# First raw-Bass version of a fused layer norm, single-head attention and LoRA feed-forward kernel, with hand-placed semaphores on five engines and a pipelined batch loop

A Trainium2 kernel in raw Bass, reviewed for correctness before it was run.

## The reference

~~~python
import numpy as np
import jax
import jax.numpy as jnp
def _softmax(x, axis=-1):
    return jax.nn.softmax(x, axis=axis)
def _gelu(x):
    return jax.nn.gelu(x, approximate=True)
def _silu(x):
    return jax.nn.silu(x)
def _sigmoid(x):
    return jax.nn.sigmoid(x)
def _layernorm(x, axis=-1, eps=1e-05):
    m = jnp.mean(x, axis=axis, keepdims=True)
    v = jnp.var(x, axis=axis, keepdims=True)
    return (x - m) / jnp.sqrt(v + eps)
def _scatter_add(tgt, idx, src, axis=0):
    return tgt.at[idx].add(src)
def _segment_sum(src, seg, n):
    return jax.ops.segment_sum(src, seg, n)
kernel_name = 'mk_prb_d1_jaxref_r4_43d43f'
def setup_inputs(seed: int=0):
    np.random.seed(seed)
    _w = jnp.asarray
    def _L0_attn_setup():
        import jax, jax.numpy as jnp
        import numpy as np
        DIM = 256
        B, S = (4, 1024)
        key = jax.random.key(seed)
        ks = jax.random.split(key, 7)
        s = 1.0 / np.sqrt(DIM)
        return {'x': jax.random.normal(ks[0], (B, S, DIM), dtype=jnp.float32), 'wq': jax.random.uniform(ks[1], (DIM, DIM), minval=-s, maxval=s, dtype=jnp.float32), 'bq': jax.random.uniform(ks[2], (DIM,), minval=-s, maxval=s, dtype=jnp.float32), 'wk': jax.random.uniform(ks[3], (DIM, DIM), minval=-s, maxval=s, dtype=jnp.float32), 'bk': jax.random.uniform(ks[4], (DIM,), minval=-s, maxval=s, dtype=jnp.float32), 'wv': jax.random.uniform(ks[5], (DIM, DIM), minval=-s, maxval=s, dtype=jnp.float32), 'bv': jax.random.uniform(ks[6], (DIM,), minval=-s, maxval=s, dtype=jnp.float32)}
    _L0_attn_in = _L0_attn_setup()
    def _L0_ffn_setup():
        import jax, jax.numpy as jnp
        import numpy as np
        ALPHA = 1.0
        key = jax.random.key(seed)
        ks = jax.random.split(key, 7)
        B, S, IN, OUT = (8, 2048, 256, 256)
        RANK, DDIM, UDIM = (4, 100, 50)
        return {'hidden_states': jax.random.normal(ks[0], (B, S, IN), dtype=jnp.float32), 'W': jax.random.normal(ks[1], (OUT, IN), dtype=jnp.float32) * 0.02, 'b': jax.random.normal(ks[2], (OUT,), dtype=jnp.float32) * 0.02, 'lora_down': jax.random.normal(ks[3], (RANK, DDIM), dtype=jnp.float32) * 0.1, 'lora_up': jax.random.normal(ks[4], (UDIM, RANK), dtype=jnp.float32) * 0.1, 'down_aux': jax.random.normal(ks[5], (DDIM, IN), dtype=jnp.float32) * 0.03, 'up_aux': jax.random.normal(ks[6], (OUT, UDIM), dtype=jnp.float32) * 0.03}
    _L0_ffn_in = _L0_ffn_setup()
    _d = {'L0_attn_x': _L0_attn_in['x'], 'L0_attn_wq': _L0_attn_in['wq'], 'L0_attn_bq': _L0_attn_in['bq'], 'L0_attn_wk': _L0_attn_in['wk'], 'L0_attn_bk': _L0_attn_in['bk'], 'L0_attn_wv': _L0_attn_in['wv'], 'L0_attn_bv': _L0_attn_in['bv'], 'L0_ffn_W': _L0_ffn_in['W'], 'L0_ffn_b': _L0_ffn_in['b'], 'L0_ffn_lora_down': _L0_ffn_in['lora_down'], 'L0_ffn_lora_up': _L0_ffn_in['lora_up'], 'L0_ffn_down_aux': _L0_ffn_in['down_aux'], 'L0_ffn_up_aux': _L0_ffn_in['up_aux']}
    _x0 = _d['L0_attn_x']
    _d['L0_attn_x'] = jax.random.normal(jax.random.fold_in(jax.random.key(seed), 1), (8, 1024, 256), dtype=_x0.dtype)
    del _x0
    return _d
def reference(L0_attn_x, L0_attn_wq, L0_attn_bq, L0_attn_wk, L0_attn_bk, L0_attn_wv, L0_attn_bv, L0_ffn_W, L0_ffn_b, L0_ffn_lora_down, L0_ffn_lora_up, L0_ffn_down_aux, L0_ffn_up_aux):
    def _L0_attn_ref(x, wq, bq, wk, bk, wv, bv):
        import jax, jax.numpy as jnp
        import numpy as np
        DIM = 256
        B, S = (4, 1024)
        scale = x.shape[-1] ** (-0.5)
        q = x @ wq.T + bq
        k = x @ wk.T + bk
        v = x @ wv.T + bv
        scores = jnp.einsum('bqd,bkd->bqk', q, k) * scale
        attn = jax.nn.softmax(scores, axis=-1)
        return jnp.einsum('bqk,bkd->bqd', attn, v)
    def _L0_ffn_ref(hidden_states, W, b, lora_down, lora_up, down_aux, up_aux):
        import jax, jax.numpy as jnp
        import numpy as np
        ALPHA = 1.0
        lilora_weight = up_aux @ (lora_up @ (lora_down @ down_aux))
        base = jnp.einsum('bsi,oi->bso', hidden_states, W) + b
        delta = jnp.einsum('bsi,oi->bso', hidden_states, lilora_weight)
        return base + ALPHA * delta
    x = L0_attn_x
    xn = _layernorm(x, axis=-1)
    x = x + _L0_attn_ref(xn, L0_attn_wq, L0_attn_bq, L0_attn_wk, L0_attn_bk, L0_attn_wv, L0_attn_bv) + _L0_ffn_ref(xn, L0_ffn_W, L0_ffn_b, L0_ffn_lora_down, L0_ffn_lora_up, L0_ffn_down_aux, L0_ffn_up_aux)
    return x
_drawn_inputs = setup_inputs
def setup_inputs(seed=0):
    import zlib
    import numpy as np
    out = dict(_drawn_inputs(seed))
    spreads = {}
    factors = {'L0_attn_wq': 4.408,
     'L0_attn_bq': 8.0,
     'L0_attn_wk': 4.331,
     'L0_attn_bk': 64.0,
     'L0_ffn_b': 2.923,
     'L0_ffn_lora_down': 2.965,
     'L0_ffn_lora_up': 3.319,
     'L0_ffn_down_aux': 3.093,
     'L0_ffn_up_aux': 3.071,
     'L0_attn_bv': 3.235}
    for name, (base, spread) in spreads.items():
        noise = np.random.default_rng([zlib.crc32(name.encode()), seed]).standard_normal(out[name].shape)
        drawn = base * np.exp(spread * noise) if base else spread * noise
        out[name] = jnp.asarray(drawn.astype(out[name].dtype))
    for name, factor in factors.items():
        out[name] = (out[name] * factor).astype(out[name].dtype)
    return out
~~~

## The kernel

A first version; none has passed the check yet.

The kernel folds `wq` and `wk` into one matrix, folds the LoRA factors into the feed-forward weight, and keeps all weights in SBUF. Each batch is normalised, transposed and projected, and attention then runs one 128-query tile at a time. Float32r high and low halves keep the products close to fp32. The next batch's load and layer norm are threaded through the current batch's tiles, and finished tiles are stored two at a time. Every cross-engine edge, and the same-engine read-after-write edges, are carried by cumulative semaphore counts.

~~~python
import concourse.bass as bass
from concourse import mybir
from contextlib import ExitStack
def attention_plus_lora_ffn(
    nc: bass.Bass,
    x: bass.AP,
    wq: bass.AP,
    bq: bass.AP,
    wk: bass.AP,
    bk: bass.AP,
    wv: bass.AP,
    bv: bass.AP,
    ffn_w: bass.AP,
    ffn_b: bass.AP,
    lora_down: bass.AP,
    lora_up: bass.AP,
    down_aux: bass.AP,
    up_aux: bass.AP,
    out: bass.AP,
):
    f32 = mybir.dt.float32
    f32r = mybir.dt.float32r
    ALU = mybir.AluOpType
    ACT = mybir.ActivationFunctionType
    AX = mybir.AxisListType
    B, S, D = x.shape
    PT = 128
    TILES = S // PT
    DT = D // PT
    HALF = S // 2
    HT = TILES // 2
    RANK, DDIM = lora_down.shape
    UDIM = lora_up.shape[0]
    SCALE = float(D) ** -0.5
    EPS = 1e-5
    DMA = 16
    x_v = x.rearrange("b (p n) d -> b p (n d)", n=TILES)
    out_v = out.rearrange("b (p n) d -> b p n d", n=TILES)
    def rows(w):
        return w.rearrange("(t p) n -> p t n", p=PT)
    def column(v):
        return v.rearrange("(t p) -> p t", p=PT)
    def row_for_all(v):
        return v.rearrange("(a n) -> a n", a=1).partition_broadcast(PT).rearrange("p a n -> p (a n)")
    ctx = ExitStack()
    with ctx:
        def sb(name, shape, dt=f32):
            return ctx.enter_context(nc.sbuf_tensor(name, shape, dt))
        def bank(name):
            return ctx.enter_context(nc.psum_tensor(name, [PT, 512], f32))
        def sem(name):
            return ctx.enter_context(nc.semaphore(name))
        wq_sb = sb("wq_sb", [PT, DT, D])
        wk_sb = sb("wk_sb", [PT, DT, D])
        wv_sb = sb("wv_sb", [PT, DT, D])
        ffn_w_sb = sb("ffn_w_sb", [PT, DT, D])
        bq_col = sb("bq_col", [PT, DT])
        bk_col = sb("bk_col", [PT, DT])
        bk_wide = sb("bk_wide", [PT, DT, PT])
        bv_all = sb("bv_all", [PT, D])
        ffn_b_all = sb("ffn_b_all", [PT, D])
        bias_all = sb("bias_all", [PT, D])
        lora_down_t = sb("lora_down_t", [DDIM, RANK])
        lora_up_t = sb("lora_up_t", [RANK, UDIM])
        down_aux_sb = sb("down_aux_sb", [DDIM, D])
        up_aux_pad = sb("up_aux_pad", [PT, DT, PT])
        up_aux_t = sb("up_aux_t", [PT, D])
        low_rank = sb("low_rank", [RANK, D])
        mid_rank = sb("mid_rank", [UDIM, D])
        ffn_w_t = sb("ffn_w_t", [PT, DT, D])
        ffn_full_t = sb("ffn_full_t", [PT, DT, D])
        identity = sb("identity", [PT, PT])
        minus_half = sb("minus_half", [PT, TILES])
        a_hi = sb("a_hi", [PT, DT, D], f32r)
        a_lo = sb("a_lo", [PT, DT, D], f32r)
        vf_hi = sb("vf_hi", [PT, DT, 2 * D], f32r)
        vf_lo = sb("vf_lo", [PT, DT, 2 * D], f32r)
        from_bias = sb("from_bias", [PT, D + DT + 1])
        c_row = from_bias[:, 0:D]
        y_bias = from_bias[:, D:D + DT]
        c_const = from_bias[:, D + DT:D + DT + 1]
        x_sb = sb("x_sb", [PT, TILES, D])
        xn = sb("xn", [PT, TILES, D])
        x_bias = sb("x_bias", [PT, TILES, D])
        prod = sb("prod", [PT, TILES, D])
        base = sb("base", [PT, TILES, D])
        stats = sb("stats", [PT, TILES, 6])
        mean_var = sb("mean_var", [PT, TILES, 2])
        var_eps = sb("var_eps", [PT, TILES])
        rstd = sb("rstd", [PT, TILES])
        c_sum = sb("c_sum", [PT, TILES])
        c = sb("c", [PT, TILES])
        xt_hi = sb("xt_hi", [PT, DT, S], f32r)
        xt_lo = sb("xt_lo", [PT, DT, S], f32r)
        yt_hi = sb("yt_hi", [PT, DT, S], f32r)
        yt_lo = sb("yt_lo", [PT, DT, S], f32r)
        v_hl = sb("v_hl", [PT, TILES, 2 * D], f32r)
        p = sb("p", [PT, S])
        pt_hi = sb("pt_hi", [PT, TILES, PT], f32r)
        pt_lo = sb("pt_lo", [PT, TILES, PT], f32r)
        half_max = sb("half_max", [PT, TILES, 2])
        full_max = sb("full_max", [PT, TILES])
        exp_bias = sb("exp_bias", [PT, TILES])
        p_sum = sb("p_sum", [PT, TILES])
        p_sum_inv = sb("p_sum_inv", [PT, TILES])
        with_low = sb("with_low", [PT, 2, D])
        out_sb = sb("out_sb", [PT, TILES, D])
        s_ps = ctx.enter_context(nc.psum_tensor("s_ps", [PT, 2 * 512], f32))
        t_ps = [bank(f"t_ps{h}") for h in range(2)]
        o_ps = [bank(f"o_ps{i}") for i in range(2)]
        g_ps = [bank(f"g_ps{i}") for i in range(2)]
        x0_loaded = [sem(f"x0_loaded{j}") for j in range(4)]
        x_loaded = sem("x_loaded")
        qk_loaded = sem("qk_loaded")
        lora_loaded = sem("lora_loaded")
        vw_loaded = sem("vw_loaded")
        bias_loaded = sem("bias_loaded")
        stored = sem("stored")
        zeroed = sem("zeroed")
        identity_made = sem("identity_made")
        bk_spread = sem("bk_spread")
        bias_made = sem("bias_made")
        a_mm = sem("a_mm")
        from_bias_mm = sem("from_bias_mm")
        weights_mm = sem("weights_mm")
        low_rank_mm = sem("low_rank_mm")
        mid_rank_mm = sem("mid_rank_mm")
        full_mm = sem("full_mm")
        a_hi_made = sem("a_hi_made")
        a_lo_made = sem("a_lo_made")
        from_bias_made = sem("from_bias_made")
        wv_hi_made = sem("wv_hi_made")
        wv_lo_made = sem("wv_lo_made")
        low_rank_made = sem("low_rank_made")
        up_aux_t_made = sem("up_aux_t_made")
        mid_rank_made = sem("mid_rank_made")
        ffn_w_t_made = sem("ffn_w_t_made")
        ffn_full_made = sem("ffn_full_made")
        ffn_hi_made = sem("ffn_hi_made")
        ffn_lo_made = sem("ffn_lo_made")
        stats_made = sem("stats_made")
        mean_var_made = sem("mean_var_made")
        var_eps_made = sem("var_eps_made")
        rstd_made = sem("rstd_made")
        xn_made = sem("xn_made")
        x_bias_made = sem("x_bias_made")
        prod_made = sem("prod_made")
        c_sum_made = sem("c_sum_made")
        c_made = sem("c_made")
        xt_mm = sem("xt_mm")
        xt_hi_made = sem("xt_hi_made")
        xt_lo_made = sem("xt_lo_made")
        yt_mm = sem("yt_mm")
        yt_hi_made = sem("yt_hi_made")
        yt_lo_made = sem("yt_lo_made")
        vf_mm = sem("vf_mm")
        v_hi_made = sem("v_hi_made")
        v_lo_made = sem("v_lo_made")
        base_made = sem("base_made")
        score_mm = sem("score_mm")
        half_max_made = sem("half_max_made")
        full_max_made = sem("full_max_made")
        exp_bias_made = sem("exp_bias_made")
        p_made = sem("p_made")
        pt_mm = sem("pt_mm")
        pt_hi_made = sem("pt_hi_made")
        pt_lo_made = sem("pt_lo_made")
        pv_mm = sem("pv_mm")
        inv_made = sem("inv_made")
        with_low_made = sem("with_low_made")
        out_made = sem("out_made")
        def wait(eng, semaphore, count):
            if isinstance(count, int) and count <= 0:
                return
            eng.wait_ge(semaphore, count)
        XT_GROUPS = [(h, d) for h in range(2) for d in range(DT)]
        xt_bank = [g_ps[0][:, :], g_ps[1][:, :], s_ps[:, 0:512], s_ps[:, 512:1024]]
        NG = len(XT_GROUPS)
        block = ctx.enter_context(nc.Block())
        @block.sync
        def _(sp):
            for j in range(4):
                n = TILES // 4
                sp.dma_start(x_sb[:, j * n:(j + 1) * n, :],
                             x_v[0, :, j * n * D:(j + 1) * n * D].rearrange("p (n d) -> p n d", d=D))\
                  .then_inc(x0_loaded[j], DMA)
            def load(b):
                sp.wait_ge(xn_made, TILES * b)
                sp.wait_ge(x_bias_made, b)
                sp.dma_start(x_sb[:, :, :], x_v[b, :, :].rearrange("p (n d) -> p n d", d=D))\
                  .then_inc(x_loaded, DMA)
            def store(b, j):
                sp.wait_ge(out_made, TILES * b + 2 * j + 2)
                sp.dma_start(out_v[b, :, 2 * j:2 * j + 2, :], out_sb[:, 2 * j:2 * j + 2, :])\
                  .then_inc(stored, DMA)
            load(1)
            with sp.Fori(0, B - 2) as b:
                for j in range(TILES // 2 - 1):
                    store(b, j)
                load(b + 2)
                store(b, TILES // 2 - 1)
            for b in range(B - 2, B):
                for j in range(TILES // 2):
                    store(b, j)
            sp.wait_ge(stored, DMA * B * TILES // 2)
        @block.gpsimd
        def _(pool):
            nc.gpsimd.memset(identity[:, :], 0.0).then_inc(zeroed, 1)
            nc.gpsimd.memset(up_aux_pad[:, :, :], 0.0).then_inc(zeroed, 1)
            nc.gpsimd.memset(minus_half[:, :], -0.5).then_inc(zeroed, 1)
            pool.wait_ge(zeroed, 1)
            nc.gpsimd.affine_select(out=identity[:, :], in_=identity[:, :], compare_op=ALU.not_equal, fill=1.0,
                                    base=0, pattern=[[-1, PT]], channel_multiplier=1).then_inc(identity_made, 1)
            pool.wait_ge(bias_loaded, 2 * DMA)
            nc.gpsimd.tensor_tensor(bias_all[:, :], bv_all[:, :], ffn_b_all[:, :], ALU.add).then_inc(bias_made, 1)
            pool.wait_ge(bias_made, 1)
            pool.wait_ge(zeroed, 3)
            def make_rstd(b):
                pool.wait_ge(mean_var_made, TILES * (b + 1))
                nc.gpsimd.tensor_scalar(var_eps[:, :], mean_var[:, :, 1], 1.0, EPS, ALU.mult, ALU.add)\
                  .then_inc(var_eps_made, 1)
                pool.wait_ge(var_eps_made, b + 1)
                nc.gpsimd.tensor_tensor(rstd[:, :], var_eps[:, :], minus_half[:, :], ALU.pow)\
                  .then_inc(rstd_made, 1)
            def make_x_bias(b):
                wait(pool, base_made, TILES * b)
                nc.gpsimd.tensor_tensor(x_bias[:, :, :], x_sb[:, :, :],
                                        bias_all[:, :].unsqueeze(1).to_broadcast([PT, TILES, D]), ALU.add)\
                  .then_inc(x_bias_made, 1)
            def make_prod(b):
                wait(pool, c_made, b)
                for h in range(2):
                    pool.wait_ge(xn_made, TILES * b + (h + 1) * HT)
                    t = slice(h * HT, (h + 1) * HT)
                    nc.gpsimd.tensor_tensor(prod[:, t, :], xn[:, t, :],
                                            c_row.unsqueeze(1).to_broadcast([PT, HT, D]), ALU.mult)\
                      .then_inc(prod_made, 1)
            for j in range(4):
                pool.wait_ge(x0_loaded[j], DMA)
            make_rstd(0)
            make_x_bias(0)
            pool.wait_ge(from_bias_made, 1)
            make_prod(0)
            with pool.Fori(1, B) as b:
                pool.wait_ge(x_loaded, DMA * b)
                make_x_bias(b)
                make_rstd(b)
                make_prod(b)
        @block.scalar
        def _(act):
            act.dma_start(wq_sb[:, :, :], rows(wq)).then_inc(qk_loaded, DMA)
            act.dma_start(wk_sb[:, :, :], rows(wk)).then_inc(qk_loaded, DMA)
            with nc.allow_non_contiguous_dma(reason="a few hundred words of biases and LoRA factors"):
                act.dma_start(bq_col[:, :], column(bq)).then_inc(qk_loaded, DMA)
                act.dma_start(bk_col[:, :], column(bk)).then_inc(qk_loaded, DMA)
                act.dma_start(lora_down_t[:, :], lora_down.rearrange("r d -> d r")).then_inc(lora_loaded, DMA)
                act.dma_start(lora_up_t[:, :], lora_up.rearrange("u r -> r u")).then_inc(lora_loaded, DMA)
            act.dma_start(down_aux_sb[:, :], down_aux).then_inc(lora_loaded, DMA)
            act.wait_ge(zeroed, 2)
            act.dma_start(up_aux_pad[:, :, 0:UDIM], rows(up_aux)).then_inc(lora_loaded, DMA)
            act.dma_start(wv_sb[:, :, :], rows(wv)).then_inc(vw_loaded, DMA)
            act.dma_start(ffn_w_sb[:, :, :], rows(ffn_w)).then_inc(vw_loaded, DMA)
            act.dma_start(bv_all[:, :], row_for_all(bv)).then_inc(bias_loaded, DMA)
            act.dma_start(ffn_b_all[:, :], row_for_all(ffn_b)).then_inc(bias_loaded, DMA)
            act.wait_ge(a_mm, 1)
            nc.scalar.activation(a_hi[:, :, :], s_ps[:, 0:512].rearrange("p (t n) -> p t n", t=DT),
                                 ACT.Copy, scale=SCALE).then_inc(a_hi_made, 1)
            act.wait_ge(low_rank_mm, 1)
            nc.scalar.activation(low_rank[:, :], o_ps[1][0:RANK, 0:D], ACT.Copy).then_inc(low_rank_made, 1)
            act.wait_ge(mid_rank_mm, 1)
            nc.scalar.activation(mid_rank[:, :], o_ps[1][0:UDIM, D:2 * D], ACT.Copy).then_inc(mid_rank_made, 1)
            act.wait_ge(weights_mm, 1)
            nc.scalar.activation(up_aux_t[:, :], t_ps[1][:, 0:D], ACT.Copy).then_inc(up_aux_t_made, 1)
            act.wait_ge(weights_mm, 2)
            nc.scalar.activation(ffn_w_t[:, :, :], t_ps[0][:, :].rearrange("p (t n) -> p t n", t=DT),
                                 ACT.Copy).then_inc(ffn_w_t_made, 1)
            act.wait_ge(weights_mm, 3)
            nc.scalar.activation(vf_hi[:, :, 0:D], s_ps[:, 512:1024].rearrange("p (t n) -> p t n", t=DT),
                                 ACT.Copy).then_inc(wv_hi_made, 1)
            act.wait_ge(ffn_full_made, 1)
            nc.scalar.activation(vf_hi[:, :, D:2 * D], ffn_full_t[:, :, :], ACT.Copy).then_inc(ffn_hi_made, 1)
            def make_xt_hi(b):
                for g, (h, d) in enumerate(XT_GROUPS):
                    act.wait_ge(xt_mm, NG * b + g + 1)
                    nc.scalar.activation(xt_hi[:, d, h * HALF:(h + 1) * HALF], xt_bank[g], ACT.Copy)\
                      .then_inc(xt_hi_made, 1)
            def make_yt_hi(b):
                for g, (h, d) in enumerate(XT_GROUPS):
                    act.wait_ge(yt_mm, NG * b + g + 1)
                    nc.scalar.activation(yt_hi[:, d, h * HALF:(h + 1) * HALF], g_ps[g % 2][:, :],
                                         ACT.Identity, bias=y_bias[:, d:d + 1]).then_inc(yt_hi_made, 1)
            def make_v_hi(b, n):
                act.wait_ge(vf_mm, TILES * b + n + 1)
                nc.scalar.activation(v_hl[:, n, 0:D], g_ps[n % 2][:, 0:D], ACT.Copy).then_inc(v_hi_made, 1)
            def make_p(b, t):
                act.wait_ge(exp_bias_made, TILES * b + t + 1)
                nc.scalar.activation(p[:, :], s_ps[:, :], ACT.Exp, bias=exp_bias[:, t:t + 1],
                                     accum_out=p_sum[:, t:t + 1]).then_inc(p_made, 1)
            def make_pt_hi(b, t):
                for h in range(2):
                    act.wait_ge(pt_mm, 2 * (TILES * b + t) + h + 1)
                    nc.scalar.activation(pt_hi[:, h * HT:(h + 1) * HT, :],
                                         t_ps[h][:, :].rearrange("p (n q) -> p n q", q=PT), ACT.Copy)\
                      .then_inc(pt_hi_made, 1)
            def batch(b, last):
                make_yt_hi(b)
                make_v_hi(b, 0)
                make_p(b, 0)
                for n in range(1, TILES):
                    make_v_hi(b, n)
                for t in range(TILES):
                    make_pt_hi(b, t)
                    if t + 1 < TILES:
                        make_p(b, t + 1)
                if not last:
                    make_xt_hi(b + 1)
            make_xt_hi(0)
            act.wait_ge(from_bias_made, 1)
            batch(0, last=False)
            with act.Fori(1, B - 1) as b:
                batch(b, last=False)
            batch(B - 1, last=True)
        @block.vector
        def _(dve):
            dve.wait_ge(qk_loaded, 4 * DMA)
            for o in range(DT):
                nc.vector.tensor_copy(bk_wide[:, o, :], bk_col[:, o:o + 1].to_broadcast([PT, PT]))\
                  .then_inc(bk_spread, 1)
            def make_stats(b, tiles):
                for n in tiles:
                    nc.vector.bn_stats(stats[:, n, :], x_sb[:, n, :]).then_inc(stats_made, 1)
            def make_mean_var(b):
                dve.wait_ge(stats_made, TILES * (b + 1))
                for n in range(TILES):
                    nc.vector.bn_aggr(mean_var[:, n, :], stats[:, n, :]).then_inc(mean_var_made, 1)
            def make_xn(b, tiles):
                dve.wait_ge(rstd_made, b + 1)
                wait(dve, xt_mm, NG * b)
                wait(dve, prod_made, 2 * b)
                for n in tiles:
                    nc.vector.tensor_scalar(xn[:, n, :], x_sb[:, n, :], mean_var[:, n, 0:1], rstd[:, n:n + 1],
                                            ALU.subtract, ALU.mult).then_inc(xn_made, 1)
            def make_xt_lo(b, groups):
                for g in groups:
                    h, d = XT_GROUPS[g]
                    dve.wait_ge(xt_hi_made, NG * b + g + 1)
                    t = slice(h * HALF, (h + 1) * HALF)
                    nc.vector.tensor_tensor(xt_lo[:, d, t], xt_bank[g], xt_hi[:, d, t].bitcast(f32),
                                            ALU.subtract).then_inc(xt_lo_made, 1)
            for j in range(4):
                dve.wait_ge(x0_loaded[j], DMA)
                make_stats(0, range(j * TILES // 4, (j + 1) * TILES // 4))
            make_mean_var(0)
            dve.wait_ge(a_hi_made, 1)
            nc.vector.scalar_tensor_tensor(a_lo[:, :, :].rearrange("p t n -> p (t n)"), s_ps[:, 0:512], SCALE,
                                           a_hi[:, :, :].rearrange("p t n -> p (t n)").bitcast(f32),
                                           ALU.mult, ALU.subtract).then_inc(a_lo_made, 1)
            dve.wait_ge(from_bias_mm, 1)
            nc.vector.tensor_scalar(from_bias[:, :], o_ps[0][:, 0:D + DT + 1], SCALE, None, ALU.mult)\
              .then_inc(from_bias_made, 1)
            dve.wait_ge(wv_hi_made, 1)
            nc.vector.tensor_tensor(vf_lo[:, :, 0:D], s_ps[:, 512:1024].rearrange("p (t n) -> p t n", t=DT),
                                    vf_hi[:, :, 0:D].bitcast(f32), ALU.subtract).then_inc(wv_lo_made, 1)
            make_xn(0, range(TILES))
            dve.wait_ge(full_mm, 1)
            dve.wait_ge(ffn_w_t_made, 1)
            nc.vector.tensor_tensor(ffn_full_t[:, :, :], o_ps[1][:, :].rearrange("p (t n) -> p t n", t=DT),
                                    ffn_w_t[:, :, :], ALU.add).then_inc(ffn_full_made, 1)
            dve.wait_ge(ffn_hi_made, 1)
            nc.vector.tensor_tensor(vf_lo[:, :, D:2 * D], ffn_full_t[:, :, :],
                                    vf_hi[:, :, D:2 * D].bitcast(f32), ALU.subtract).then_inc(ffn_lo_made, 1)
            make_xt_lo(0, range(NG))
            dve.wait_ge(from_bias_made, 1)
            def make_c(b, h):
                dve.wait_ge(prod_made, 2 * b + h + 1)
                nc.vector.tensor_reduce(c_sum[:, h * HT:(h + 1) * HT], prod[:, h * HT:(h + 1) * HT, :],
                                        AX.X, ALU.add).then_inc(c_sum_made, 1)
            def add_c_const(b):
                dve.wait_ge(c_sum_made, 2 * b + 2)
                nc.vector.tensor_scalar(c[:, :], c_sum[:, :], c_const, None, ALU.add).then_inc(c_made, 1)
            def make_yt_lo(b, g):
                h, d = XT_GROUPS[g]
                t = slice(h * HALF, (h + 1) * HALF)
                dve.wait_ge(yt_hi_made, NG * b + g + 1)
                nc.vector.scalar_tensor_tensor(yt_lo[:, d, t], g_ps[g % 2][:, :], y_bias[:, d:d + 1],
                                               yt_hi[:, d, t].bitcast(f32), ALU.add, ALU.subtract)\
                  .then_inc(yt_lo_made, 1)
            def make_v_lo_and_base(b, n):
                dve.wait_ge(v_hi_made, TILES * b + n + 1)
                nc.vector.tensor_tensor(v_hl[:, n, D:2 * D], g_ps[n % 2][:, 0:D],
                                        v_hl[:, n, 0:D].bitcast(f32), ALU.subtract).then_inc(v_lo_made, 1)
                if n == 0:
                    dve.wait_ge(x_bias_made, b + 1)
                nc.vector.tensor_tensor(base[:, n, :], g_ps[n % 2][:, D:2 * D], x_bias[:, n, :], ALU.add)\
                  .then_inc(base_made, 1)
            def make_exp_bias(b, t):
                for h in range(2):
                    dve.wait_ge(score_mm, 2 * (TILES * b + t) + h + 1)
                    nc.vector.tensor_reduce(half_max[:, t, h:h + 1], s_ps[:, h * 512:(h + 1) * 512],
                                            AX.X, ALU.max).then_inc(half_max_made, 1)
                dve.wait_ge(half_max_made, 2 * (TILES * b + t) + 2)
                if t == 0:
                    dve.wait_ge(c_made, b + 1)
                nc.vector.scalar_tensor_tensor(full_max[:, t:t + 1], half_max[:, t, 0:1], half_max[:, t, 1:2],
                                               c[:, t:t + 1], ALU.max, ALU.add).then_inc(full_max_made, 1)
                dve.wait_ge(full_max_made, TILES * b + t + 1)
                nc.vector.tensor_tensor(exp_bias[:, t:t + 1], c[:, t:t + 1], full_max[:, t:t + 1], ALU.subtract)\
                  .then_inc(exp_bias_made, 1)
            def make_pt_lo(b, t):
                for h in range(2):
                    dve.wait_ge(pt_hi_made, 2 * (TILES * b + t) + h + 1)
                    n = slice(h * HT, (h + 1) * HT)
                    nc.vector.tensor_tensor(pt_lo[:, n, :], t_ps[h][:, :].rearrange("p (n q) -> p n q", q=PT),
                                            pt_hi[:, n, :].bitcast(f32), ALU.subtract).then_inc(pt_lo_made, 1)
                dve.wait_ge(p_made, TILES * b + t + 1)
                nc.vector.reciprocal(p_sum_inv[:, t:t + 1], p_sum[:, t:t + 1]).then_inc(inv_made, 1)
            def make_out(b, t):
                dve.wait_ge(pv_mm, TILES * b + t + 1)
                dve.wait_ge(inv_made, TILES * b + t + 1)
                nc.vector.scalar_tensor_tensor(with_low[:, t % 2, :], o_ps[t % 2][:, D:2 * D],
                                               p_sum_inv[:, t:t + 1], base[:, t, :], ALU.mult, ALU.add)\
                  .then_inc(with_low_made, 1)
                dve.wait_ge(with_low_made, TILES * b + t + 1)
                wait(dve, stored, DMA * (TILES // 2 * (b - 1) + t // 2 + 1))
                nc.vector.scalar_tensor_tensor(out_sb[:, t, :], o_ps[t % 2][:, 0:D], p_sum_inv[:, t:t + 1],
                                               with_low[:, t % 2, :], ALU.mult, ALU.add).then_inc(out_made, 1)
            def next_layer_norm(b, t):
                if t == 0:
                    dve.wait_ge(x_loaded, DMA * b)
                if t < 3:
                    make_stats(b, [range(0, 3), range(3, 6), range(6, 8)][t])
                elif t == 3:
                    make_mean_var(b)
                elif t < 7:
                    make_xn(b, [range(0, 2), range(2, 5), range(5, 8)][t - 4])
            def batch(b, last):
                make_yt_lo(b, 0)
                make_yt_lo(b, 1)
                make_c(b, 0)
                make_yt_lo(b, 2)
                make_c(b, 1)
                make_yt_lo(b, 3)
                add_c_const(b)
                make_exp_bias(b, 0)
                for n in range(TILES):
                    make_v_lo_and_base(b, n)
                for t in range(TILES):
                    make_pt_lo(b, t)
                    if t + 1 < TILES:
                        make_exp_bias(b, t + 1)
                    elif not last:
                        make_xt_lo(b + 1, range(0, 2))
                    if t > 0:
                        make_out(b, t - 1)
                    if not last:
                        next_layer_norm(b + 1, t)
                if not last:
                    make_xt_lo(b + 1, range(2, NG))
                make_out(b, TILES - 1)
            batch(0, last=False)
            with dve.Fori(1, B - 1) as b:
                batch(b, last=False)
            batch(B - 1, last=True)
        @block.tensor
        def _(pe):
            pe.wait_ge(qk_loaded, 4 * DMA)
            for d in range(DT):
                for o in range(DT):
                    mm = nc.tensor.matmul(s_ps[:, d * D:(d + 1) * D], wq_sb[:, o, d * PT:(d + 1) * PT],
                                          wk_sb[:, o, :], start=(o == 0), stop=(o == DT - 1))
            mm.then_inc(a_mm, 1)
            pe.wait_ge(bk_spread, DT)
            for o in range(DT):
                nc.tensor.matmul(o_ps[0][:, 0:D], bk_wide[:, o, :], wq_sb[:, o, :],
                                 start=(o == 0), stop=(o == DT - 1))
            for d in range(DT):
                for o in range(DT):
                    nc.tensor.matmul(o_ps[0][:, D + d:D + d + 1], wk_sb[:, o, d * PT:(d + 1) * PT],
                                     bq_col[:, o:o + 1], start=(o == 0), stop=(o == DT - 1))
            for o in range(DT):
                mm = nc.tensor.matmul(o_ps[0][:, D + DT:D + DT + 1], bk_wide[:, o, :], bq_col[:, o:o + 1],
                                      start=(o == 0), stop=(o == DT - 1))
            mm.then_inc(from_bias_mm, 1)
            pe.wait_ge(lora_loaded, 4 * DMA)
            nc.tensor.matmul(o_ps[1][0:RANK, 0:D], lora_down_t[:, :], down_aux_sb[:, :],
                             start=True, stop=True).then_inc(low_rank_mm, 1)
            pe.wait_ge(identity_made, 1)
            for o in range(DT):
                mm = nc.tensor.transpose(t_ps[1][:, o * PT:(o + 1) * PT], up_aux_pad[:, o, :], identity[:, :])
            mm.then_inc(weights_mm, 1)
            pe.wait_ge(low_rank_made, 1)
            nc.tensor.matmul(o_ps[1][0:UDIM, D:2 * D], lora_up_t[:, :], low_rank[:, :],
                             start=True, stop=True).then_inc(mid_rank_mm, 1)
            pe.wait_ge(vw_loaded, 2 * DMA)
            for w_sb, w_ps in ((ffn_w_sb, t_ps[0][:, :]), (wv_sb, s_ps[:, 512:1024])):
                for d in range(DT):
                    for o in range(DT):
                        mm = nc.tensor.transpose(w_ps[:, d * D + o * PT:d * D + (o + 1) * PT],
                                                 w_sb[:, o, d * PT:(d + 1) * PT], identity[:, :])
                mm.then_inc(weights_mm, 1)
            pe.wait_ge(mid_rank_made, 1)
            pe.wait_ge(up_aux_t_made, 1)
            for d in range(DT):
                mm = nc.tensor.matmul(o_ps[1][:, d * D:(d + 1) * D], mid_rank[:, d * PT:(d + 1) * PT],
                                      up_aux_t[0:UDIM, :], start=True, stop=True)
            mm.then_inc(full_mm, 1)
            def transpose_x(b):
                wait(pe, base_made, TILES * b)
                for g, (h, d) in enumerate(XT_GROUPS):
                    if d == 0:
                        pe.wait_ge(xn_made, TILES * b + (h + 1) * HT)
                    for n in range(HT):
                        mm = nc.tensor.transpose(xt_bank[g][:, n * PT:(n + 1) * PT],
                                                 xn[:, h * HT + n, d * PT:(d + 1) * PT], identity[:, :])
                    mm.then_inc(xt_mm, 1)
            def split_products(ps, left_hi, left_lo, right_hi, right_lo):
                for d in range(DT):
                    nc.tensor.matmul(ps, left_hi(d), right_hi(d), start=(d == 0), stop=False)
                    nc.tensor.matmul(ps, left_hi(d), right_lo(d), start=False, stop=False)
                    mm = nc.tensor.matmul(ps, left_lo(d), right_hi(d), start=False, stop=(d == DT - 1))
                return mm
            def project_y(b):
                for g, (h, do) in enumerate(XT_GROUPS):
                    if do == 0:
                        pe.wait_ge(xt_lo_made, NG * b + 2 * h + 2)
                    if g >= 2:
                        pe.wait_ge(yt_lo_made, NG * b + g - 1)
                    t = slice(h * HALF, (h + 1) * HALF)
                    o = slice(do * PT, (do + 1) * PT)
                    split_products(g_ps[g % 2][:, :],
                                   lambda d: a_hi[:, d, o], lambda d: a_lo[:, d, o],
                                   lambda d: xt_hi[:, d, t], lambda d: xt_lo[:, d, t]).then_inc(yt_mm, 1)
            def project_vf(b, n):
                if n < 2:
                    pe.wait_ge(yt_lo_made, NG * b + n + 3)
                else:
                    pe.wait_ge(base_made, TILES * b + n - 1)
                t = slice(n * PT, (n + 1) * PT)
                split_products(g_ps[n % 2][:, :],
                               lambda d: xt_hi[:, d, t], lambda d: xt_lo[:, d, t],
                               lambda d: vf_hi[:, d, :], lambda d: vf_lo[:, d, :]).then_inc(vf_mm, 1)
            def scores(b, t):
                if t % HT == 0:
                    pe.wait_ge(yt_lo_made, NG * b + (2 if t == 0 else 4))
                if t == 0:
                    pe.wait_ge(xt_lo_made, NG * (b + 1))
                q = slice(t * PT, (t + 1) * PT)
                for h in range(2):
                    k = slice(h * HALF, (h + 1) * HALF)
                    split_products(s_ps[:, h * 512:(h + 1) * 512],
                                   lambda d: yt_hi[:, d, q], lambda d: yt_lo[:, d, q],
                                   lambda d: xt_hi[:, d, k], lambda d: xt_lo[:, d, k]).then_inc(score_mm, 1)
            def transpose_p(b, t):
                pe.wait_ge(p_made, TILES * b + t + 1)
                for h in range(2):
                    for n in range(HT):
                        mm = nc.tensor.transpose(t_ps[h][:, n * PT:(n + 1) * PT],
                                                 p[:, (h * HT + n) * PT:(h * HT + n + 1) * PT], identity[:, :])
                    mm.then_inc(pt_mm, 1)
            def p_times_v(b, t):
                if t == 0:
                    pe.wait_ge(v_lo_made, TILES * (b + 1))
                wait(pe, out_made, TILES * b + t - 1)
                for n in range(TILES):
                    if n % HT == 0:
                        pe.wait_ge(pt_lo_made, 2 * (TILES * b + t) + n // HT + 1)
                    def high():
                        return nc.tensor.matmul(o_ps[t % 2][:, :], pt_hi[:, n, :], v_hl[:, n, :],
                                                start=(n == 0), stop=(n == TILES - 1))
                    if n == 0:
                        high()
                    nc.tensor.matmul(o_ps[t % 2][:, 0:D], pt_lo[:, n, :], v_hl[:, n, 0:D],
                                     start=False, stop=False)
                    if n > 0:
                        mm = high()
                mm.then_inc(pv_mm, 1)
            def batch(b, last):
                project_y(b)
                scores(b, 0)
                for n in range(TILES):
                    project_vf(b, n)
                for t in range(TILES):
                    transpose_p(b, t)
                    if t + 1 < TILES:
                        scores(b, t + 1)
                    elif not last:
                        transpose_x(b + 1)
                    p_times_v(b, t)
            pe.wait_ge(a_lo_made, 1)
            pe.wait_ge(wv_lo_made, 1)
            transpose_x(0)
            pe.wait_ge(ffn_lo_made, 1)
            pe.wait_ge(from_bias_made, 1)
            batch(0, last=False)
            with pe.Fori(1, B - 1) as b:
                batch(b, last=False)
            batch(B - 1, last=True)
_INS = ["L0_attn_x", "L0_attn_wq", "L0_attn_bq", "L0_attn_wk", "L0_attn_bk", "L0_attn_wv", "L0_attn_bv",
        "L0_ffn_W", "L0_ffn_b", "L0_ffn_lora_down", "L0_ffn_lora_up", "L0_ffn_down_aux", "L0_ffn_up_aux"]
def kernel(**inputs):
    import numpy as _np
    import concourse.bacc as _bacc
    from concourse import mybir as _mybir
    from concourse.bass_utils import run_bass_kernel_spmd as _run
    nc = _bacc.Bacc("TRN2", target_bir_lowering=False, num_devices=1)
    arrays, args = {}, []
    for name in _INS:
        a = _np.ascontiguousarray(inputs[name])
        arrays[f"in_{name}"] = a
        args.append(nc.dram_tensor(f"in_{name}", a.shape, _mybir.dt.from_np(a.dtype), kind="ExternalInput").ap())
    shape = tuple(inputs["L0_attn_x"].shape)
    args.append(nc.dram_tensor("out_0", shape, _mybir.dt.float32, kind="ExternalOutput").ap())
    attention_plus_lora_ffn(nc, *args)
    r = _run(nc, [arrays], core_ids=[0])
    return r.results[0]["out_0"]
~~~

## The check

The check is the build for the chip, then a run in the instruction-level simulator with its race detector on. The run must end, and the outputs must be finite and agree with the reference within bounds. The ways it can end:

A. it passes
B. a data race: two accesses to the same memory (SBUF, PSUM or DRAM) that nothing orders, a PSUM bank conflict among them
C. a semaphore race: a wait that different increments can meet, or an increment or clear that is not ordered with a wait and can change what the wait sees
D. deadlock or hang: instructions wait on each other for ever, whether the build finds the cycle, the simulator stops, or the run times out
E. NaN or inf turns up in an output or on the way
F. wrong values: finite, but they differ from the reference by more than the check allows
G. a read of memory that was never written or still holds another tile's data, or an access out of bounds
H. the build refuses the kernel: no space, an operand or instruction that the hardware rules do not allow, or a check of the builder such as low-precision accumulation
I. the chip stops the program with an error

## The review, before the run

**Space and build.** SBUF use is about 145 KiB per partition. PSUM use is exactly eight banks: `s_ps` has two, and `t_ps`, `o_ps` and `g_ps` have two each. There are about 63 semaphores. No matmul output exceeds 512 fp32 columns, and no Vector instruction takes two PSUM tensors. All float32r operands are written as float32r. The least familiar instruction is the Pool `ALU.pow` with a tensor exponent.

**Algebra and layout.** Row `p*8+n` maps to tile `n` for queries, keys, values and output alike. `A = wq^T wk`, `y_bias = wk^T bq`, the LoRA chain and the transposed weights have the right orientation. Adding `bv` after the softmax is valid because its rows sum to one. `c` cancels in the normalisation. The three-term splits keep score error small.

**PSUM banks.**
- `g_ps`: `project_vf` waits for `yt_lo_made` at 4b+n+3, then for `base_made` at 8b+n-1, which is the tile two back. Safe.
- `s_ps`: `transpose_p` waits on `p_made` before `scores(b, t + 1)` or `transpose_x(b + 1)` overwrites it. `scores(b, 0)` waits for `xt_lo_made` at 4(b+1). Safe.
- `t_ps`: `p_times_v` waits for both `pt_lo_made` counts before the next `transpose_p`. Safe.
- `o_ps`: `out_made` at 8b+t-1 means output t-2 is finished. The setup uses are closed by `from_bias_made` and `ffn_lo_made`. Safe.
- ScalarE and VectorE reads of one bank for a high and a low half are chained by the `*_hi_made` waits; for the scores, ScalarE's `Exp` follows VectorE's reads through `exp_bias_made`.
- In `p_times_v`, the full-width `start=True` matmul comes first and both halves accumulate after it. Safe.

**SBUF reuse.**
- `x_sb`: `load(b)` waits for `xn_made` 8b and `x_bias_made` b, so only one `x_loaded` DMA is in flight. Safe.
- `xn` waits for `xt_mm` and `prod_made`. `prod` waits for `c_made`. `x_bias` waits for `base_made`. Safe.
- `p`, `pt_hi`, `yt_hi`, `xt_hi` and `v_hl` are rewritten only after later PE work has signalled. Safe.
- `base[:, 7, :]` in the last batch has no direct wait. Later VectorE increments pass through PE to `pv_mm`, which orders it.

**Loop counts and deadlock.** SP, Pool and the three compute engines cover batches 0 to 7 consistently. `load(b+2)` sits after store 2; it needs `xn` of batch b+1, finished at t=6, which is also when output 5 is made. No cycle was found.

**DMA semaphores.** `qk_loaded`, `lora_loaded`, `vw_loaded` and `bias_loaded` are awaited only at their full totals. The four first-batch loads have separate semaphores, `x0_loaded[j]`, so their partial waits are unambiguous.

**Least trusted: `stored`.** All stores increment one semaphore, and VectorE waits at partial totals: `wait(dve, stored, DMA * (TILES // 2 * (b - 1) + t // 2 + 1))`.
- For b=1, t=0 the threshold is 16, meant to prove that store (0,0) has finished reading `out_sb[:, 0:2, :]`.
- SP issues stores (0,0) to (0,3) with waits on `out_made` only. No store waits for an earlier one, so all four can be in flight.
- By the count alone, store (0,1) could supply the 16, or two stores could supply 8 each. By the count alone, the same holds for thresholds 32 and 48; only 64 is unambiguous.
- The Trainium skill's page "DMA: Bandwidth & Descriptors" says completion is not FIFO per issuing engine. It also says that two in-flight DMAs sharing a semaphore can let such a wait pass early.
- In practice the stores are spaced by whole tiles and will probably finish in order, so the data would likely be right. The program does not prove that order. A detector working from ordering, not timing, should object at this wait. One that treats the SP queue as FIFO would let it through.

**Chances.** A 35%, B 9%, C 43%, D 2%, E 1%, F 3%, G 1%, H 5%, I 1%.

Forecast: C

## The result

The version failed with a semaphore race.

~~~text
SemaphoreRace: DVE (I-1196) waits for semaphore $109 stored >= 64, which can be met by SP (I-108) (incremented it to 64) and also by SP (I-89) (incremented it to 112): on hardware the wait may pass after either.
~~~

## The repair

A later version passed the same check. Against the failing version:

~~~diff
--- before.py
+++ after.py
@@ -71,6 +71,7 @@
         ffn_full_t = sb("ffn_full_t", [PT, DT, D])
         identity = sb("identity", [PT, PT])
         minus_half = sb("minus_half", [PT, TILES])
+        eps_all = sb("eps_all", [PT, TILES])
         a_hi = sb("a_hi", [PT, DT, D], f32r)
         a_lo = sb("a_lo", [PT, DT, D], f32r)
         vf_hi = sb("vf_hi", [PT, DT, 2 * D], f32r)
@@ -115,7 +116,7 @@
         lora_loaded = sem("lora_loaded")
         vw_loaded = sem("vw_loaded")
         bias_loaded = sem("bias_loaded")
-        stored = sem("stored")
+        stored = [sem(f"stored{j}") for j in range(TILES // 2)]
         zeroed = sem("zeroed")
         identity_made = sem("identity_made")
         bk_spread = sem("bk_spread")
@@ -192,7 +193,7 @@
             def store(b, j):
                 sp.wait_ge(out_made, TILES * b + 2 * j + 2)
                 sp.dma_start(out_v[b, :, 2 * j:2 * j + 2, :], out_sb[:, 2 * j:2 * j + 2, :])\
-                  .then_inc(stored, DMA)
+                  .then_inc(stored[j], DMA)
             load(1)
             with sp.Fori(0, B - 2) as b:
                 for j in range(TILES // 2 - 1):
@@ -202,22 +203,24 @@
             for b in range(B - 2, B):
                 for j in range(TILES // 2):
                     store(b, j)
-            sp.wait_ge(stored, DMA * B * TILES // 2)
+            for j in range(TILES // 2):
+                sp.wait_ge(stored[j], DMA * B)
         @block.gpsimd
         def _(pool):
             nc.gpsimd.memset(identity[:, :], 0.0).then_inc(zeroed, 1)
             nc.gpsimd.memset(up_aux_pad[:, :, :], 0.0).then_inc(zeroed, 1)
             nc.gpsimd.memset(minus_half[:, :], -0.5).then_inc(zeroed, 1)
+            nc.gpsimd.memset(eps_all[:, :], EPS).then_inc(zeroed, 1)
             pool.wait_ge(zeroed, 1)
             nc.gpsimd.affine_select(out=identity[:, :], in_=identity[:, :], compare_op=ALU.not_equal, fill=1.0,
                                     base=0, pattern=[[-1, PT]], channel_multiplier=1).then_inc(identity_made, 1)
             pool.wait_ge(bias_loaded, 2 * DMA)
             nc.gpsimd.tensor_tensor(bias_all[:, :], bv_all[:, :], ffn_b_all[:, :], ALU.add).then_inc(bias_made, 1)
             pool.wait_ge(bias_made, 1)
-            pool.wait_ge(zeroed, 3)
+            pool.wait_ge(zeroed, 4)
             def make_rstd(b):
                 pool.wait_ge(mean_var_made, TILES * (b + 1))
-                nc.gpsimd.tensor_scalar(var_eps[:, :], mean_var[:, :, 1], 1.0, EPS, ALU.mult, ALU.add)\
+                nc.gpsimd.tensor_tensor(var_eps[:, :], mean_var[:, :, 1], eps_all[:, :], ALU.add)\
                   .then_inc(var_eps_made, 1)
                 pool.wait_ge(var_eps_made, b + 1)
                 nc.gpsimd.tensor_tensor(rstd[:, :], var_eps[:, :], minus_half[:, :], ALU.pow)\
@@ -330,7 +333,6 @@
                 for n in tiles:
                     nc.vector.bn_stats(stats[:, n, :], x_sb[:, n, :]).then_inc(stats_made, 1)
             def make_mean_var(b):
-                dve.wait_ge(stats_made, TILES * (b + 1))
                 for n in range(TILES):
                     nc.vector.bn_aggr(mean_var[:, n, :], stats[:, n, :]).then_inc(mean_var_made, 1)
             def make_xn(b, tiles):
@@ -350,6 +352,7 @@
             for j in range(4):
                 dve.wait_ge(x0_loaded[j], DMA)
                 make_stats(0, range(j * TILES // 4, (j + 1) * TILES // 4))
+            dve.wait_ge(stats_made, TILES)
             make_mean_var(0)
             dve.wait_ge(a_hi_made, 1)
             nc.vector.scalar_tensor_tensor(a_lo[:, :, :].rearrange("p t n -> p (t n)"), s_ps[:, 0:512], SCALE,
@@ -421,7 +424,7 @@
                                                p_sum_inv[:, t:t + 1], base[:, t, :], ALU.mult, ALU.add)\
                   .then_inc(with_low_made, 1)
                 dve.wait_ge(with_low_made, TILES * b + t + 1)
-                wait(dve, stored, DMA * (TILES // 2 * (b - 1) + t // 2 + 1))
+                wait(dve, stored[t // 2], DMA * b)
                 nc.vector.scalar_tensor_tensor(out_sb[:, t, :], o_ps[t % 2][:, 0:D], p_sum_inv[:, t:t + 1],
                                                with_low[:, t % 2, :], ALU.mult, ALU.add).then_inc(out_made, 1)
             def next_layer_norm(b, t):
@@ -450,6 +453,8 @@
                         make_exp_bias(b, t + 1)
                     elif not last:
                         make_xt_lo(b + 1, range(0, 2))
+                    if t == 3 and not last:
+                        dve.wait_ge(stats_made, TILES * (b + 2))
                     if t > 0:
                         make_out(b, t - 1)
                     if not last:
~~~

## Which parts matter

Each of these was run through the same check:

- only the part of the repair at lines 74 to 74 (from `a_hi = sb("a_hi", [PT, DT, D], f32r)`) of the failing version: failed with a semaphore race, as before
- only the part of the repair at lines 333 to 353 (from `dve.wait_ge(stats_made, TILES * (b + 1))`) of the failing version: failed with a semaphore race, as before
- the repair without its part at lines 217 to 220 (from `pool.wait_ge(zeroed, 3)`) of the failing version: passed the check
- the repair without its part at lines 333 to 353 (from `dve.wait_ge(stats_made, TILES * (b + 1))`) of the failing version: passed the check

## Why

All output stores increment one semaphore: `store(b, j)` ends in `.then_inc(stored, DMA)`. Before VectorE rewrites a tile of `out_sb`, it executes `wait(dve, stored, DMA * (TILES // 2 * (b - 1) + t // 2 + 1))`. That count is meant to prove that the previous batch's store of the same tile pair has finished. It only proves that a certain number of increments have arrived, from whichever stores.

With `TILES` = 8 and `DMA` = 16, the count is 16 * (4 * (b - 1) + t // 2 + 1). It is 64 only for b = 1 and t // 2 = 3, which is the wait before output tile 6 or tile 7 of batch 1. The intended meaning is that stores (0,0) to (0,3) are done, so `out_sb[:, 6:8, :]` may be overwritten.

By then more stores can have been issued.
- `store(b, j)` waits for `out_made` at 8b + 2j + 2, so store (1,2) needs 14.
- At the wait for t = 6, VectorE has made 8 + 6 = 14 outputs, so stores (1,0), (1,1) and (1,2) may all be in flight.
- Store (1,3) needs 16 and cannot be issued before the waits of both tiles.

Four stores of batch 0 and three of batch 1 are seven increments of 16, which is 112. The tool's two values fit this. In issue order the fourth store is (0,3), the last in the SP loop body, and the seventh is (1,2), the third store in the body. The instruction numbers agree, since I-89 precedes I-108 in the code. This matching is a count from the code; the tool does not name the stores.

Until its final wait on the total of `stored`, SP waits only on `out_made` before a store, or on `xn_made` and `x_bias_made` before a load, and not on an earlier store. Increments from batch 1's stores can therefore bring the count to 64 while store (0,3) still reads tiles 6 and 7.

The repair gives each tile pair its own semaphore: `.then_inc(stored[j], DMA)` and `wait(dve, stored[t // 2], DMA * b)`. Store (b, j) needs both outputs of pair j, and at least the second of them comes after this wait. When the wait executes, only the b stores of that pair from earlier batches can have incremented `stored[j]`. A value of 16 * b thus means all of them are complete, and at most one store per semaphore is in flight. This is a cure: the missing ordering now exists. The final loop of `sp.wait_ge(stored[j], DMA * B)` follows from the split.

The other changes do not touch `stored`, and the runs give no sign that they are the cure. Only the `eps_all` allocation, or only the part at lines 333 to 353 for `stats_made`, failed as before. The repair without the `zeroed` and `var_eps` part passed, and so did the repair without the 333 to 353 part. The `stored` lines were in both of these passing runs. They were not run alone, nor was the separate `if t == 3 and not last:` wait left out.

The report does not say why it names 64 rather than 16, 32 or 48; before its first wait on `stored`, VectorE has waited for load(2), which SP issues behind stores (0,0) to (0,2). It also does not say whether I-1196 belongs to t = 6 or t = 7.

## On a chip

It could do harm. The Trainium skill's page "DMA: Bandwidth & Descriptors" says that a DMA's engines finish independently and that two in-flight DMAs sharing a semaphore can let a wait pass early, so one lagging engine of store (0,3) could still be reading `out_sb` when VectorE overwrites it, and batch 1's values would land in batch 0's output. Batch 1's projections and scores lie between the two batches' stores, so the lag would have to be long; nothing shown measures it.

## The review in hindsight

The forecast of C was right, and the review quoted the faulty wait. The deciding step was to ask whether any store waits for an earlier one ("No store waits for an earlier one, so all four can be in flight") and to conclude that increments from one store can stand in for another's.

The clause "only 64 is unambiguous." was wrong. The tool reported exactly the wait at 64. The review counted only batch 0's four stores. It did not compare `sp.wait_ge(out_made, TILES * b + 2 * j + 2)` with the 14 outputs already made when tile 6 of batch 1 reaches its wait. That comparison lets stores (1,0) to (1,2) in and takes the semaphore to 112.

## What to carry to other kernels

When several DMAs share one semaphore, list every DMA that can have been issued by the time a wait executes, including those of the next trip. If their increments together exceed the awaited count, and nothing else orders the counted DMAs before the wait or before the others, the wait does not say which DMA is done. Give each reused buffer slot its own semaphore, and check that the awaited count is the most that can have arrived by then; here that split was in every version shown to pass. A total over a whole batch is no safer than a partial one when the next batch's transfers can already be in flight.
